# A change to a kernel

A Trainium2 kernel in raw Bass. Each change is traced through the code before it is run; then its result is given, and at the end why.

## The inputs

From the reference program:

~~~python
kernel_name = 'mk_decoder_preln_d1_seqx_r8_756cb6'
~~~

The reference program's inputs, by name, type and shape:

~~~text
x: float32 [4, 256, 256]
ctx_1024: float32 [4, 256, 128]
L0_attn_Wq: float32 [256, 2048]
L0_attn_Wk: float32 [256, 2048]
L0_attn_Wv: float32 [256, 2048]
L0_attn_Wb: float32 [256, 16]
L0_attn_bb: float32 [16]
L0_attn_Wg: float32 [256, 2048]
L0_attn_Wo: float32 [2048, 256]
L0_attn_qconv_w: float32 [2048, 4]
L0_attn_qconv_b: float32 [2048]
L0_attn_kconv_w: float32 [2048, 4]
L0_attn_kconv_b: float32 [2048]
L0_attn_qn_w: float32 [128]
L0_attn_qn_b: float32 [128]
L0_attn_kn_w: float32 [128]
L0_attn_kn_b: float32 [128]
L0_xattn_Wq: float32 [128, 128]
L0_xattn_bq: float32 [128]
L0_xattn_Wk: float32 [128, 128]
L0_xattn_bk: float32 [128]
L0_ffn_gate_weight: float32 [16, 256]
L0_ffn_e_score_correction_bias: float32 [16]
L0_ffn_gate_w: float32 [16, 128, 256]
L0_ffn_up_w: float32 [16, 128, 256]
L0_ffn_down_w: float32 [16, 256, 128]
L0_ffn_sh_gate_w: float32 [256, 256]
L0_ffn_sh_up_w: float32 [256, 256]
L0_ffn_sh_down_w: float32 [256, 256]
~~~

## The kernel

This version passes the check below. Parts that the changes do not touch are left out, as marked.

~~~python
import math
from contextlib import ExitStack
import concourse.bass as bass
from concourse import mybir
F32 = mybir.dt.float32
F32R = mybir.dt.float32r
I32 = mybir.dt.int32
ALU = mybir.AluOpType
ACT = mybir.ActivationFunctionType
AX = mybir.AxisListType
P = 128
B, L, D = 4, 256, 256
T = B * L
TT = T // P
KT = D // P
N = 512
NCH = T // N
BPC = N // L
H = 16
G = 4
NG = H // G
NP = H // 2
PW = 2 * P
RT = TT * 16
TAPS = 4
PRM = TAPS + 3
DW = L + P
E_ROUTED, E_SHARED = 16, 2
E_ALL = E_ROUTED + E_SHARED
EG = 4
EPG = E_ROUTED // EG
TOPK_GROUP, TOP_K = 2, 4
ROUTED_SCALE = 2.5
EPS = 1e-5
RSQRT_SEED = 1597463007.0
VERY_NEGATIVE = -3.0e38
C_HEAD = 10
def c_values(g, k):
    n = G * g + k if isinstance(g, int) else None
    if n is not None and n < 2:
        return 2 + 8 * n
    return g * (C_HEAD * G) + (C_HEAD * k - 2)
def c_project(g, k):
    last = isinstance(g, int) and G * g + k == H - 1
    return c_values(g, k) + (0 if last else 2)
def c_scores(g, k):
    first = isinstance(g, int) and G * g + k < 2
    return c_project(g, k) + (0 if first else 2)
def c_outputs(g, k):
    return c_scores(g, k) + B
def head(g, k):
    return (g + k // G if k // G else g), k % G
def has(g, k):
    return not isinstance(g, int) or 0 <= G * g + k < H
def units(g, k, per, more=0):
    return g * (G * per) + (k * per + more)
def uses(g, k, ring):
    return g * (G // ring) + (k // ring + 1)
class Steps:
    def __init__(self, eng, sem, body=0):
        self.eng, self.sem, self.n, self.g, self.body = eng, sem, 0, 0, body
    def did(self, ins):
        ins.then_inc(self.sem, 1)
        self.n += 1
        return self.n
    def after(self, n):
        if self.n and n:
            self.eng.wait_ge(self.sem, self.g * self.body + n)
    def enter(self, g):
        self.g, self.start = g, self.n
    def leave(self, rounds):
        assert self.n - self.start == self.body, (self.n - self.start, self.body)
        self.g, self.n = 0, self.n + self.body * (rounds - 1)
def decoder_layer(nc, x_in, ctx_in, xw_in, xb_in, wb_in, bb_in, w_in, prm_in, wv_in, wo_in,
                  rw_in, rb_in, ident_in, tie_in, out):
    obet_rows = nc.dram_tensor("obet_rows", [H, B * DW], F32).ap()
    route_rows = nc.dram_tensor("route_rows", [E_ROUTED, T], F32).ap()
    ctx = ExitStack()
    with ctx:
        def sb(name, cols, dt=F32, parts=P):
            return ctx.enter_context(nc.sbuf_tensor(name, [parts, cols], dt))
        def sem(name):
            return ctx.enter_context(nc.semaphore(name))
# ... lines 84 to 107 left out
        qk = sb("qk", 2 * T)
# ... lines 109 to 112 left out
        gated_hi = sb("gated_hi", G * T, F32R)
        gated_lo = sb("gated_lo", G * T, F32R)
# ... lines 115 to 140 left out
        more, same, before, tile_start = (raw[:, i * RT:(i + 1) * RT] for i in range(4))
# ... lines 142 to 150 left out
        def two(n, c):
            return slice(n % 2 * T + c * N, n % 2 * T + (c + 1) * N)
        def e_bank(n, c, j):
            return bank[6 + j] if isinstance(n, int) and n == 2 and c == 0 else e_ring[2 * c + j]
        def e_count(n, c):
            if isinstance(n, int) and n <= E_SHARED:
                return n + E_SHARED * c
            return n * NCH + (c + 1 - NCH)
        def weighted(n, c):
            if n <= E_SHARED:
                return prod[:, two(n, c)]
            o = n % 2 * 3 * T + c * N
            return gate[:, o:o + N]
        def early(n):
            return (wv_hi[:, 64:64 + 3 * D], wv_lo[:, 64:64 + 3 * D]) if n == 3 else (
                wo_hi[:, 0:3 * D], wo_lo[:, 0:3 * D])
        bank = [ctx.enter_context(nc.psum_tensor(f"bank{i}", [P, N], F32)) for i in range(8)]
        a_ring, t_ring, c_ring = bank[0:2], bank[2:6], bank[6:8]
        e_ring, y_acc = bank[0:4], bank[4:8]
        p_acc = bank[2:6]
        mix_acc = bank[4:8]
        energy = (bank[0], bank[1], bank[4], bank[7])
        att_units = (0, NCH, 1, NCH + 1)
        ld = {n: sem("ld_" + n) for n in
              ("const", "tie", "ctx", "beta", "router", "obet", "wo", "obet_rows", "route_rows", "out")}
        ld_x = [sem(f"ld_x{i}") for i in range(NCH)]
        ld_w = [sem(f"ld_w{i}") for i in range(2)]
        ld_down = [sem(f"ld_down{i}") for i in range(2)]
        ld_prm = [sem(f"ld_prm{i}") for i in range(G)]
        ld_wv = [sem(f"ld_wv{i}") for i in range(2)]
        ld_route = [sem(f"ld_route{i}") for i in range(2)]
        a_full, a_copied, gate_drained = sem("a_full"), sem("a_copied"), sem("gate_drained")
        t_full, t_drained = sem("t_full"), sem("t_drained")
        c_full, c_drained = sem("c_full"), sem("c_drained")
        w_hi_ready, w_lo_ready = sem("w_hi_ready"), sem("w_lo_ready")
        wv_hi_ready, wv_lo_ready = sem("wv_hi_ready"), sem("wv_lo_ready")
        down_hi_ready, down_lo_ready = sem("down_hi_ready"), sem("down_lo_ready")
        wo_hi_ready, wo_lo_ready = sem("wo_hi_ready"), sem("wo_lo_ready")
        gated_hi_ready, gated_lo_ready = sem("gated_hi_ready"), sem("gated_lo_ready")
        p_full, p_added = sem("p_full"), sem("p_added")
        taps_done, conv_done, silu_done = sem("taps_done"), sem("conv_done"), sem("silu_done")
        stats_ready, rstd_ready = sem("stats_ready"), sem("rstd_ready")
        decay_ready = sem("decay_ready")
        dve_step = sem("dve_step")
        ln_rstd, ln_norm_act, ln_norm_dve = sem("ln_rstd"), sem("ln_norm_act"), sem("ln_norm_dve")
        small_split = sem("small_split")
        ln_full, ln_out, ln_split = sem("ln_full"), sem("ln_out"), sem("ln_split")
        x_qk_full, x_qk_ready = sem("x_qk_full"), sem("x_qk_ready")
        x_energy, x_max, x_exp, x_recip = sem("x_energy"), sem("x_max"), sem("x_exp"), sem("x_recip")
# ... lines 200 to 214 left out
        def _(sp):
# ... lines 216 to 223 left out
            def load_weights(g, k):
                s = k % 2
                if not (isinstance(g, int) and G * g + k < 2):
                    sp.wait_ge(w_hi_ready, units(g, k, 1, -1))
                    sp.wait_ge(w_lo_ready, units(g, k, 1, -1))
                n = G * g + k
                sp.dma_start(w_raw[:, s * 3 * D:(s + 1) * 3 * D],
                             w_in[bass.ds(n, 1), :, :].rearrange("a p c -> (a p) c")).then_inc(ld_w[s], 16)
            def load_params(g, k):
                s = k % G
                if not (isinstance(g, int) and G * g + k < G):
                    sp.wait_ge(t_drained, units(g, k - G + 1, 8))
                n = G * g + k
                sp.dma_start(prm[:, s * 2 * PRM:(s + 1) * 2 * PRM],
                             prm_in[bass.ds(n, 1), :, :].rearrange("a p c -> (a p) c")).then_inc(ld_prm[s], 16)
            def load_obet(g, k):
                if not (isinstance(g, int) and G * g + k < 1):
                    sp.wait_ge(decay_ready, units(g, k, 1))
                n = G * g + k
                sp.dma_start(obet[:, :], obet_rows[bass.ds(n, 1), :].broadcast_to([P, B * DW])
                             ).then_inc(ld["obet"], 16)
            def load_values(pair, s):
                sp.dma_start(wv_raw[:, s * N:(s + 1) * N],
                             wv_in[bass.ds(pair, 1), :, :].rearrange("a p c -> (a p) c")).then_inc(ld_wv[s], 16)
            def load_projection(pair):
                if not (isinstance(pair, int) and pair == 0):
                    sp.wait_ge(wo_lo_ready, pair)
                sp.dma_start(wo_raw[:, :], wo_in[bass.ds(pair, 1), :, :].rearrange("a p c -> (a p) c")
                             ).then_inc(ld["wo"], 16)
# ... lines 253 to 285 left out
            def load_expert(n, s):
                m = n + (H - 1)
                sp.dma_start(w_raw[:, s * 3 * D:(s + 1) * 3 * D],
                             w_in[bass.ds(m, 1), :, :].rearrange("a p c -> (a p) c")).then_inc(ld_w[s], 16)
# ... lines 290 to 300 left out
            def load_route(e, s):
                if not (isinstance(e, int) and e < 2):
                    sp.wait_ge(e_weighted, e * NCH - NCH)
                sp.dma_start(wbc[:, s * T:(s + 1) * T],
                             route_rows[bass.ds(e, 1), :].broadcast_to([P, T])).then_inc(ld_route[s], 16)
            def load_gate_up(n, s):
                sp.wait_ge(w_lo_ready, n + (H - 2))
                m = n + (H - 1)
                sp.dma_start(w_raw[:, s * 3 * D:s * 3 * D + 2 * D],
                             w_in[bass.ds(m, 1), :, 0:2 * D].rearrange("a p c -> (a p) c")).then_inc(ld_w[s], 16)
            def load_down(n, s):
                sp.wait_ge(down_lo_ready, n - 6)
                m = n + (H - 1)
                sp.dma_start(w_raw[:, s * 3 * D + 2 * D:(s + 1) * 3 * D],
                             w_in[bass.ds(m, 1), :, 2 * D:3 * D].rearrange("a p c -> (a p) c")
                             ).then_inc(ld_down[s], 16)
# ... lines 317 to 329 left out
        def _(pool):
            def split_low(g, k):
                s = k % 2
                pool.wait_ge(w_hi_ready, units(g, k, 1, 1))
                if not (isinstance(g, int) and G * g + k < 2):
                    pool.wait_ge(a_full, units(g, k - 1, 6))
                w = slice(s * 3 * D, (s + 1) * 3 * D)
                nc.gpsimd.tensor_tensor(w_lo[:, w], w_raw[:, w], w_hi[:, w].bitcast(F32),
                                        ALU.subtract).then_inc(w_lo_ready, 1)
            def low_values(pair, s):
                w = slice(s * N, (s + 1) * N)
                pool.wait_ge(wv_hi_ready, pair + 1)
                nc.gpsimd.tensor_tensor(wv_lo[:, w], wv_raw[:, w], wv_hi[:, w].bitcast(F32),
                                        ALU.subtract).then_inc(wv_lo_ready, 1)
            def last_tap(g, k, some):
                for u in some:
                    pool.wait_ge(taps_done, units(g, k, 4, u + 1))
                    y = conv_of[k % 2][:, u * N:(u + 1) * N].rearrange("p (b t) -> p b t", b=BPC)[:, :, TAPS - 1:L]
                    r = tap0[:, u * N:(u + 1) * N].rearrange("p (b t) -> p b t", b=BPC)[:, :, 0:L - TAPS + 1]
                    nc.gpsimd.tensor_tensor(y, r, y, ALU.add).then_inc(conv_done, 1)
            def gated_low(g, k, c):
                cc = slice(k % G * T + c * N, k % G * T + (c + 1) * N)
                pool.wait_ge(gated_hi_ready, units(g, k, NCH, c + 1))
                nc.gpsimd.tensor_tensor(gated_lo[:, cc], gated[:, c * N:(c + 1) * N], gated_hi[:, cc].bitcast(F32),
                                        ALU.subtract).then_inc(gated_lo_ready, 1)
            def low_projection(pair, s):
                w = slice(s * 2 * D, (s + 1) * 2 * D)
                pool.wait_ge(wo_hi_ready, pair + 1)
                nc.gpsimd.tensor_tensor(wo_lo[:, w], wo_raw[:, :], wo_hi[:, w].bitcast(F32),
                                        ALU.subtract).then_inc(wo_lo_ready, 1)
            pool.wait_ge(ln_rstd, NCH)
            split_low(0, 0)
            low_values(0, 0)
            split_low(0, 1)
            last_tap(0, 0, range(2 * NCH))
            def low_shared(g, k):
                if k % 2:
                    if has(g, k):
                        low_projection(g * 2 + k // 2, k // 2 % 2)
                elif has(g, k + 2):
                    low_values(g * 2 + (k // 2 + 1), (k // 2 + 1) % 2)
            last_tap(0, 1, (0,))
            split_low(0, 2)
            def step(g, k):
                pool.wait_ge(rstd_ready, units(g, k, 1, 1))
                if has(g, k - 1):
                    gated_low(*head(g, k - 1), 0)
                if has(g, k + 1):
                    last_tap(*head(g, k + 1), (1,))
                    last_tap(*head(g, k + 1), (2,))
                low_shared(g, k)
                if has(g, k + 1):
                    last_tap(*head(g, k + 1), (3,))
                if has(g, k - 1):
                    gated_low(*head(g, k - 1), 1)
                if has(g, k + 2):
                    last_tap(*head(g, k + 2), (0,))
                if has(g, k + 1):
                    split_low(*head(g, k + 3))
            step(0, 0)
            step(0, 1)
            for g in range(NG - 1):
                for k in (2, 3):
                    step(g, k)
                for k in (0, 1):
                    step(g + 1, k)
            for k in (2, 3):
                step(NG - 1, k)
            def gate_up_low(n, s):
                w = slice(s * 3 * D, s * 3 * D + 2 * D)
                pool.wait_ge(w_hi_ready, n + H)
                nc.gpsimd.tensor_tensor(w_lo[:, w], w_raw[:, w], w_hi[:, w].bitcast(F32),
                                        ALU.subtract).then_inc(w_lo_ready, 1)
            def down_low(n, s):
                w = slice(s * 3 * D + 2 * D, (s + 1) * 3 * D)
                pool.wait_ge(down_hi_ready, n - 4)
                nc.gpsimd.tensor_tensor(w_lo[:, w], w_raw[:, w], w_hi[:, w].bitcast(F32),
                                        ALU.subtract).then_inc(down_lo_ready, 1)
            def early_low(n):
                hi, lo = early(n)
                s = 1 - n % 2
                pool.wait_ge(w_hi_ready, n + H)
                nc.gpsimd.tensor_tensor(lo, w_raw[:, s * 3 * D:(s + 1) * 3 * D], hi.bitcast(F32),
                                        ALU.subtract).then_inc(w_lo_ready, 1)
            def weigh(n, m, s, c):
                pool.wait_ge(u_prod, n * NCH + (c + 1 - NCH))
                if not (isinstance(n, int) and n < 5):
                    pool.wait_ge(e_hi, n * NCH + (c + 1 - 3 * NCH))
                    pool.wait_ge(e_lo, n * NCH + (c + 1 - 3 * NCH))
                nc.gpsimd.tensor_tensor(weighted(m, c), prod[:, two(m, c)],
                                        wbc[:, s * T + c * N:s * T + (c + 1) * N],
                                        ALU.mult).then_inc(e_weighted, 1)
            pool.wait_ge(ln_norm_dve, 2 * 3 * NCH)
            early_low(3)
            early_low(4)
            pool.wait_ge(r_ready, 1)
            gate_up_low(5, 0)
            gate_up_low(6, 1)
            def step(n, m, s, up=True, down=True):
                pool.wait_ge(ld_route[s], n * 8 - (1 + s) * 8)
                weigh(n, m, s, 0)
                if up:
                    gate_up_low(n + 1, 1 - s)
                weigh(n, m, s, 1)
                if down:
                    down_low(n, s)
# ... lines 436 to 445 left out
        def _(act):
            def half_norm(i, c):
                act.wait_ge(ln_rstd, NCH * i + c + 1)
                for t in (G * c, G * c + 1):
                    nc.scalar.activation(x_norm[:, t * D:(t + 1) * D], x[:, t * D:(t + 1) * D],
                                         ACT.Identity, scale=rstd[:, t:t + 1],
                                         bias=nmr[:, t:t + 1]).then_inc(ln_norm_act, 1)
            def half_out(i, c, dst):
                for kt in range(KT):
                    act.wait_ge(ln_full, (NCH * i + c) * KT + kt + 1)
                    nc.scalar.activation(dst[:, kt * T + c * N:kt * T + (c + 1) * N],
                                         bank[2 * c + kt][:, :], ACT.Copy).then_inc(ln_out, 1)
            def context_out(u):
                act.wait_ge(x_qk_full, u + 1)
                nc.scalar.activation(attT[:, u * N:(u + 1) * N], bank[4 + u][:, :], ACT.Identity,
                                     bias=xb[:, u // NCH:u // NCH + 1]).then_inc(x_qk_ready, 1)
            act.wait_ge(ld["beta"], 32)
            nc.scalar.activation(wb_hi, wb, ACT.Copy).then_inc(small_split, 1)
            def high(g, k):
                s = k % 2
                w = slice(s * 3 * D, (s + 1) * 3 * D)
                act.wait_ge(ld_w[s], uses(g, k, 2) * 16)
                if not (isinstance(g, int) and G * g + k < 2):
                    act.wait_ge(a_full, units(g, k - 1, 6))
                nc.scalar.activation(w_hi[:, w], w_raw[:, w], ACT.Copy).then_inc(w_hi_ready, 1)
            def high_values(g, k):
                s = (k // 2 + 1) % 2
                w = slice(s * N, (s + 1) * N)
                act.wait_ge(ld_wv[s], g * 16 + (16 if k == 0 else 32))
                if not (isinstance(g, int) and G * g + k < 2):
                    act.wait_ge(c_full, c_values(g, k - 2) + 2)
                nc.scalar.activation(wv_hi[:, w], wv_raw[:, w], ACT.Copy).then_inc(wv_hi_ready, 1)
            def first_taps(g, k, some):
                act.wait_ge(ld_prm[k % G], uses(g, k, G) * 16)
# ... lines 480 to 490 left out
            def gates(g, k, some):
                if isinstance(g, int) and G * g + k == 1:
                    act.wait_ge(ld["obet_rows"], 16)
                for c in some:
                    act.wait_ge(a_full, units(g, k, 6, 4 + c + 1))
                    if not (isinstance(g, int) and G * g + k < G - 1):
                        act.wait_ge(c_full, c_scores(g, k - G + 1) + B)
                    nc.scalar.activation(gate[:, (k % G) * T + c * N:(k % G) * T + (c + 1) * N],
                                         a_ring[c % 2][:, :], ACT.Silu).then_inc(gate_drained, 1)
            def silu(g, k, some):
                for u in some:
                    act.wait_ge(conv_done, units(g, k, 4, u + 1))
                    c = conv_of[k % 2][:, u * N:(u + 1) * N]
                    nc.scalar.activation(c, c, ACT.Silu).then_inc(silu_done, 1)
            def normalise(g, k, some):
                act.wait_ge(rstd_ready, units(g, k, 1, 1))
                for u in some:
                    act.wait_ge(t_full, units(g, k, 8, u + 1))
                    if not (isinstance(g, int) and G * g + k < 1):
                        act.wait_ge(t_full, units(g, k - 1, 8, 4 + u + 1))
                    for i in range(G):
                        t = u * G + i
                        ins = nc.scalar.activation(tok[:, t * P:(t + 1) * P], t_ring[u][:, i * P:(i + 1) * P],
                                                   ACT.Identity, scale=rstd[:, t:t + 1], bias=nmr[:, t:t + 1])
                    ins.then_inc(t_drained, 1)
            def affine(g, k, some):
                for u in some:
                    o = (k % G) * 2 * PRM + (u // NCH) * PRM + TAPS + 1
                    act.wait_ge(t_full, units(g, k, 8, 4 + u + 1))
                    if not (isinstance(g, int) and G * g + k < 1):
                        act.wait_ge(c_full, c_scores(g, k - 1) + B)
                    nc.scalar.activation(qk[:, u * N:(u + 1) * N], t_ring[u][:, :], ACT.Identity,
                                         scale=prm[:, o:o + 1], bias=prm[:, o + 1:o + 2]).then_inc(t_drained, 1)
            def gated_high(g, k, c):
                cc = slice(k % G * T + c * N, k % G * T + (c + 1) * N)
                act.wait_ge(c_drained, c_outputs(g, k) + (c + 1))
                nc.scalar.activation(gated_hi[:, cc], gated[:, c * N:(c + 1) * N],
                                     ACT.Copy).then_inc(gated_hi_ready, 1)
            def high_projection(pair, s):
                w = slice(s * 2 * D, (s + 1) * 2 * D)
                act.wait_ge(ld["wo"], pair * 16 + 16)
                nc.scalar.activation(wo_hi[:, w], wo_raw[:, :], ACT.Copy).then_inc(wo_hi_ready, 1)
            high(0, 0)
            act.wait_ge(ld_wv[0], 16)
            nc.scalar.activation(wv_hi[:, 0:N], wv_raw[:, 0:N], ACT.Copy).then_inc(wv_hi_ready, 1)
            context_out(0)
            context_out(1)
            for c in range(NCH):
                half_norm(0, c)
# ... lines 540 to 553 left out
            def shared_high(g, k):
                if k % 2:
                    high_projection(g * 2 + k // 2, k // 2)
                elif has(g, k + 2):
                    high_values(g, k)
            def context_exp(some):
                for t in some:
                    act.wait_ge(x_max, 2 * (t // 2) + 2)
                    nc.scalar.activation(att[:, t * L:(t + 1) * L],
                                         energy[t // 2][:, (t % 2) * L:(t % 2 + 1) * L], ACT.Exp,
                                         bias=small[:, t:t + 1],
                                         accum_out=small[:, TT + t:TT + t + 1]).then_inc(x_exp, 1)
            def context_soft(half):
                act.wait_ge(x_recip, half + 1)
                for t in range(half * G, (half + 1) * G):
                    nc.scalar.activation(att[:, t * L:(t + 1) * L], att[:, t * L:(t + 1) * L], ACT.Copy,
                                         scale=small[:, 2 * TT + t:2 * TT + t + 1]).then_inc(x_soft, 1)
            def context_att(half):
                for i, u in enumerate(att_units[2 * half:2 * half + 2], 2 * half):
                    act.wait_ge(x_attT_full, i + 1)
                    nc.scalar.activation(attT[:, u * N:(u + 1) * N], bank[i % 2][:, :],
                                         ACT.Copy).then_inc(x_attT_ready, 1)
            high(0, 2)
            silu(0, 1, (0,))
            first_taps(0, 1, (2,))
            first_taps(0, 1, (3,))
            def step(g, k):
                shared_high(g, k)
                normalise(g, k, (0,))
                normalise(g, k, (1,))
                normalise(g, k, (2,))
                normalise(g, k, (3,))
                affine(g, k, (0,))
                if has(g, k + 1):
                    gates(*head(g, k + 1), (0,))
                affine(g, k, (1,))
                if has(g, k + 1):
                    silu(*head(g, k + 1), (1,))
                    gates(*head(g, k + 1), (1,))
                affine(g, k, (2,))
                affine(g, k, (3,))
                if has(g, k + 1):
                    silu(*head(g, k + 1), (2,))
                    silu(*head(g, k + 1), (3,))
                if has(g, k + 2):
                    first_taps(*head(g, k + 2), (0,))
                if has(g, k - 1):
                    gated_high(*head(g, k - 1), 1)
                if has(g, k + 2):
                    first_taps(*head(g, k + 2), (1,))
                if has(g, k + 1):
                    high(*head(g, k + 3))
                if has(g, k + 2):
                    silu(*head(g, k + 2), (0,))
                    first_taps(*head(g, k + 2), (2,))
                    first_taps(*head(g, k + 2), (3,))
                if has(g, k + 1):
                    gated_high(g, k, 0)
            step(0, 0)
            step(0, 1)
            for g in range(NG - 1):
                for k in (2, 3):
                    step(g, k)
                for k in (0, 1):
                    step(g + 1, k)
            step(NG - 1, 2)
            g, k = NG - 1, 3
            shared_high(g, k)
            normalise(g, k, range(2 * NCH))
            affine(g, k, range(2 * NCH))
            gated_high(g, k - 1, 1)
            context_exp(range(G))
            def early_high(n):
                hi, _ = early(n)
                s = 1 - n % 2
                act.wait_ge(ld_w[s], n * 8 + (8 * (H - 1 - s) + 16))
                if n == 3:
                    act.wait_ge(c_full, c_values(NG - 1, 2) + 2)
                else:
                    act.wait_ge(p_full, TT // 2)
                nc.scalar.activation(hi, w_raw[:, s * 3 * D:(s + 1) * 3 * D], ACT.Copy).then_inc(w_hi_ready, 1)
            def gate_up_high(n, s):
                act.wait_ge(ld_w[s], n * 8 + (8 * (H - 1 - s) + 16))
                if isinstance(n, int) and n < 7:
                    act.wait_ge(e_full, (n - 4) * 4)
                else:
                    act.wait_ge(e_full, n * 4 - 8)
                w = slice(s * 3 * D, s * 3 * D + 2 * D)
                nc.scalar.activation(w_hi[:, w], w_raw[:, w], ACT.Copy).then_inc(w_hi_ready, 1)
            def down_high(n, s):
                if not (isinstance(n, int) and n < 7):
                    act.wait_ge(ld_down[s], n * 8 - (40 + 8 * s))
                act.wait_ge(e_down, n - 2)
                w = slice(s * 3 * D + 2 * D, (s + 1) * 3 * D)
                nc.scalar.activation(w_hi[:, w], w_raw[:, w], ACT.Copy).then_inc(down_hi_ready, 1)
            def gate_silu(n, m, chunks=range(NCH)):
                for c in chunks:
                    act.wait_ge(e_full, e_count(n, c) * 2 - 1)
                    if not (isinstance(n, int) and n < 3):
                        act.wait_ge(u_prod, e_count(n - 2, c))
                    nc.scalar.activation(silu_g[:, two(m, c)], e_bank(n, c, 0)[:, :], ACT.Silu).then_inc(g_silu, 1)
            def act_high(n, m, chunks=range(NCH)):
                for c in chunks:
                    if m <= E_SHARED:
                        act.wait_ge(u_prod, e_count(n, c))
                    else:
                        act.wait_ge(e_weighted, n * NCH + (c + 1 - 3 * NCH))
                        act.wait_ge(e_down, n - 2)
                    nc.scalar.activation(act_hi[:, two(m, c)], weighted(m, c), ACT.Copy).then_inc(e_hi, 1)
            act.wait_ge(ld["router"], 32)
            nc.scalar.activation(rw_hi, rw, ACT.Copy).then_inc(small_split, 1)
            context_soft(0)
            context_exp((4, 5))
# ... lines 667 to 683 left out
            def router_scores(c):
                act.wait_ge(r_full, c + 1)
                nc.scalar.activation(scoreT[:, c * N:(c + 1) * N], bank[4 + c][0:E_ROUTED, :],
                                     ACT.Sigmoid).then_inc(r_score, 1)
            router_scores(0)
            router_scores(1)
            act.wait_ge(r_tok_full, 1)
            nc.scalar.activation(score, bank[4][:, 0:TT * E_ROUTED], ACT.Copy).then_inc(r_tok_ready, 1)
            gate_silu(1, 1, (1,))
            act_high(1, 1, (1,))
# ... lines 694 to 698 left out
            for c in range(NCH):
                act.wait_ge(r_tr_full, c + 1)
                nc.scalar.activation(routeT[:, c * N:(c + 1) * N], e_ring[2 + c][0:E_ROUTED, :],
                                     ACT.Copy).then_inc(r_tr_ready, 1)
            def step(n, m, s, up=True):
                gate_silu(n, m)
                if up:
                    gate_up_high(n + 1, 1 - s)
                act_high(n, m)
                down_high(n, s)
# ... lines 709 to 721 left out
        def _(dve):
# ... lines 723 to 742 left out
                def square_times(factor):
                    steps.after(a)
                    b = steps.did(nc.vector.tensor_tensor(s_t[:, c], s_y[:, c], s_y[:, c], ALU.mult))
                    steps.after(b)
                    b = steps.did(nc.vector.scalar_tensor_tensor(
                        out=s_t[:, c], in0=s_t[:, c], scalar=factor / width, in1=s_var[:, c],
                        op0=ALU.mult, op1=ALU.mult))
                    steps.after(b)
# ... lines 751 to 767 left out
            def x_stats(t):
                return nc.vector.bn_stats(stats[:, 6 * t:6 * t + 6], x[:, t * D:(t + 1) * D])
            def half_norm(i, c):
                dve.wait_ge(ln_rstd, NCH * i + c + 1)
                for t in (G * c + 2, G * c + 3):
                    nc.vector.tensor_scalar(x_norm[:, t * D:(t + 1) * D], x[:, t * D:(t + 1) * D],
                                            rstd[:, t:t + 1], nmr[:, t:t + 1], ALU.mult,
                                            ALU.add).then_inc(ln_norm_dve, 1)
            def half_low(i, c):
                for kt in range(KT):
                    cc = slice(kt * T + c * N, kt * T + (c + 1) * N)
                    dve.wait_ge(ln_out, (NCH * i + c) * KT + kt + 1)
                    nc.vector.tensor_tensor(xT_lo[:, cc], bank[2 * c + kt][:, :], xT_hi[:, cc].bitcast(F32),
                                            ALU.subtract).then_inc(ln_split, 1)
            obet_zero = steps.did(nc.vector.memset(obetT, 0.0))
            a = steps.did(nc.vector.memset(dmask[:, :], 0.0))
# ... lines 784 to 799 left out
            dve.wait_ge(small_split, 1)
            nc.vector.tensor_tensor(wb_lo, wb, wb_hi.bitcast(F32), ALU.subtract).then_inc(b_lo_ready, 1)
            def context_max(e):
                dve.wait_ge(x_energy, e + 1)
                for t in (2 * e, 2 * e + 1):
                    nc.vector.tensor_reduce(small[:, t:t + 1], energy[e][:, (t % 2) * L:(t % 2 + 1) * L],
                                            op=ALU.max, axis=AX.X, negate=True).then_inc(x_max, 1)
            def context_recip(half):
                dve.wait_ge(x_exp, G * (half + 1))
                t = slice(G * half, G * (half + 1))
                nc.vector.reciprocal(small[:, 2 * TT:3 * TT][:, t], small[:, TT:2 * TT][:, t]).then_inc(x_recip, 1)
            bt_v = beta_tok[:, :].rearrange("p (t h) -> p t h", t=TT)
            def scale_values(at, h, s, units, first=0):
                for i, u in enumerate(units, first):
                    dve.wait_ge(c_full, at + (i + 1))
                    o = s * TT * PW + u * N
                    nc.vector.tensor_tensor(
                        values[:, o:o + N].rearrange("p (t h c) -> p t h c", t=2, h=2),
                        c_ring[i % 2][:, :].rearrange("p (t h c) -> p t h c", t=2, h=2),
                        bt_v[:, 2 * u:2 * u + 2, bass.ds(h, 2)].unsqueeze(3).broadcast_to([P, 2, 2, P]),
                        ALU.mult).then_inc(c_drained, 1)
            def head_decay(g, k):
                dve.wait_ge(ld["obet"], units(g, k, 16, 16))
                if not (isinstance(g, int) and G * g + k < 1):
                    dve.wait_ge(c_drained, c_scores(g, k - 1) + B)
                nc.vector.tensor_tensor_scan(decay[:, :], obet[:, :],
                                             dmask[:, :], 0.0, ALU.mult, ALU.add).then_inc(decay_ready, 1)
            def head_stats(g, k, some):
                for u in some:
                    dve.wait_ge(t_full, units(g, k, 8, u + 1))
                    for i in range(G):
                        t = u * G + i
                        ins = nc.vector.bn_stats(stats[:, 6 * t:6 * t + 6], t_ring[u][:, i * P:(i + 1) * P])
                    if u == 2 * NCH - 1:
                        ins.then_inc(stats_ready, 1)
            def head_factors(g, k):
                if not (isinstance(g, int) and G * g + k < 1):
                    dve.wait_ge(t_drained, units(g, k - 1, 8, 4))
                dve.wait_ge(stats_ready, units(g, k, 1, 1))
                norm_factors(2 * TT, P).then_inc(rstd_ready, 1)
# ... lines 840 to 853 left out
            def decayed(g, k, some):
                dve.wait_ge(decay_ready, units(g, k, 1, 1))
                for b in some:
                    dve.wait_ge(c_full, c_scores(g, k) + (b + 1))
                    bb_ = slice(b * DW, (b + 1) * DW)
                    nc.vector.tensor_tensor(probs[:, bb_], c_ring[b % 2][:, 0:DW], decay[:, bb_],
                                            ALU.mult).then_inc(c_drained, 1)
            def gated_out(g, k, c):
                dve.wait_ge(gate_drained, units(g, k, NCH, NCH))
                dve.wait_ge(c_full, c_outputs(g, k) + (c + 1))
                if not (isinstance(g, int) and G * g + k < 1):
                    dve.wait_ge(gated_lo_ready, units(g, k, NCH, c - 1))
                nc.vector.tensor_tensor(gated[:, c * N:(c + 1) * N], c_ring[c % 2][:, :],
                                        gate[:, k * T + c * N:k * T + (c + 1) * N],
                                        ALU.mult).then_inc(c_drained, 1)
            def add_projection(at, i, u):
                dve.wait_ge(c_full, at + (i + 1))
                xs = x[:, u * N:(u + 1) * N]
                nc.vector.tensor_tensor(xs, c_ring[u % 2][:, :], xs, ALU.add).then_inc(c_drained, 1)
            taps(0, 0, 0)
            taps(0, 0, 1)
# ... lines 875 to 891 left out
            def scale_unit(g, k, i):
                scale_values(c_values(g, k), g * G + (k + k % 2), (k + 1) // 2 % 2, (2 - 2 * (k % 2) + i,), i)
            def add_unit(g, k, i):
                add_projection(c_project(g, k), i, 2 * (k % 2) + i)
# ... lines 896 to 943 left out
            def add_stats(us, full, banks, drained):
                for u in us:
                    dve.wait_ge(full, u + 1)
                    xs = x[:, u * N:(u + 1) * N]
                    nc.vector.tensor_tensor(xs, banks[u][:, :], xs, ALU.add).then_inc(drained, 1)
                for t in range(2 * us[0], 2 * us[-1] + 2):
                    dve.wait_ge(drained, t // 2 + 1)
                    ins = x_stats(t)
                steps.after(steps.did(ins))
            def norm_half(i, c):
                norm_factors(G, D, G * c).then_inc(ln_rstd, 1)
                half_norm(i, c)
# ... lines 956 to 965 left out
            dve.wait_ge(small_split, 2)
            nc.vector.tensor_tensor(rw_lo, rw, rw_hi.bitcast(F32), ALU.subtract).then_inc(r_lo_ready, 1)
            add_stats((0, 1), x_mix_full, mix_acc, x_mixed)
            norm_half(2, 0)
# ... lines 970 to 973 left out
            def u_times(n, m, chunks=range(NCH)):
                for c in chunks:
                    dve.wait_ge(e_full, e_count(n, c) * 2)
                    dve.wait_ge(g_silu, e_count(n, c))
                    if not (isinstance(n, int) and n < 5):
                        dve.wait_ge(e_weighted, n * NCH + (c + 1 - 5 * NCH))
                    elif n > E_SHARED:
                        dve.wait_ge(e_hi, (n - 3) * NCH + c + 1)
                        dve.wait_ge(e_lo, (n - 3) * NCH + c + 1)
                    nc.vector.tensor_tensor(prod[:, two(m, c)], e_bank(n, c, 1)[:, :], silu_g[:, two(m, c)],
                                            ALU.mult).then_inc(u_prod, 1)
            def act_low(n, m, chunks=range(NCH)):
                for c in chunks:
                    dve.wait_ge(e_hi, n * NCH + (c + 1 - NCH))
                    nc.vector.tensor_tensor(act_lo[:, two(m, c)], weighted(m, c),
                                            act_hi[:, two(m, c)].bitcast(F32),
                                            ALU.subtract).then_inc(e_lo, 1)
            u_times(1, 1, (0,))
            half_low(2, 1)
            u_times(2, 2, (0,))
            def by_tile(ap):
                return ap.rearrange("p (t e) -> p t e", t=TT)
            def spread(ap, n):
                return ap.unsqueeze(2).broadcast_to([P, TT, n])
            def op(*instructions):
                steps.after(steps.did(instructions[-1]))
# ... lines 1000 to 1077 left out
        def _(pe):
            def mm(o, l, r, start, stop):
                return nc.tensor.matmul(o, l, r, start=start, stop=stop)
            def mm3(o, l_hi, l_lo, r_hi, r_lo, start, stop, loose=False):
                nc.tensor.matmul(o, l_hi, r_lo, start=start, stop=False, skip_group_check=loose)
                nc.tensor.matmul(o, l_lo, r_hi, start=False, stop=False, skip_group_check=loose)
                return nc.tensor.matmul(o, l_hi, r_hi, start=False, stop=stop, skip_group_check=loose)
            def half_transpose(i, c):
                pe.wait_ge(ln_norm_act, 2 * (NCH * i + c + 1))
                pe.wait_ge(ln_norm_dve, 2 * (NCH * i + c + 1))
                for kt in range(KT):
                    for j in range(G):
                        t = c * G + j
                        ins = nc.tensor.transpose(bank[2 * c + kt][:, j * P:(j + 1) * P],
                                                  x_norm[:, t * D + kt * P:t * D + (kt + 1) * P], ident[:, :])
                    ins.then_inc(ln_full, 1)
            def context_qk(u):
                pe.wait_ge(ld["ctx"], 48)
                s, c = divmod(u, NCH)
                mm(bank[4 + u][:, :], xw[:, s * P:(s + 1) * P], ctxT[:, c * N:(c + 1) * N],
                   True, True).then_inc(x_qk_full, 1)
            context_qk(0)
            context_qk(1)
# ... lines 1101 to 1105 left out
            def energies(b):
                if b < 2:
                    pe.wait_ge(gate_drained, NCH * (H - 1) + b + 1)
                elif b == 2:
                    pe.wait_ge(t_drained, 8 * (H - 1) + 4 + 3)
                else:
                    pe.wait_ge(c_drained, c_outputs(NG - 1, G - 1) + 2)
                for t in (2 * b, 2 * b + 1):
                    ins = mm(energy[b][:, (t % 2) * L:(t % 2 + 1) * L], qctx[:, t * P:(t + 1) * P],
                             kctx[:, b * L:(b + 1) * L], True, True)
                ins.then_inc(x_energy, 1)
# ... lines 1117 to 1130 left out
            def beta_logits():
                pe.wait_ge(b_lo_ready, 1)
                for c in range(NCH):
                    for kt in range(KT):
                        w = slice(kt * H, (kt + 1) * H)
                        ins = mm3(bank[2 + c][0:H, :], wb_hi[:, w], wb_lo[:, w],
                                  xs_(xT_hi, kt, c * N, (c + 1) * N), xs_(xT_lo, kt, c * N, (c + 1) * N),
                                  kt == 0, kt == KT - 1)
                    ins.then_inc(b_full, 1)
            def beta_tokens():
                pe.wait_ge(b_ready, NCH)
                for t in range(TT):
                    ins = nc.tensor.transpose(bank[2][:, t * H:(t + 1) * H], betaT[:, t * P:(t + 1) * P],
                                              ident[0:H, 0:H])
                ins.then_inc(b_tok_full, 1)
            def xs_(t_, kt, a, b):
                return t_[:, kt * T + a:kt * T + b]
            def values_of(at, s, units, split, first=0):
                pe.wait_ge(wv_lo_ready, split)
                for i, u in enumerate(units, first):
# ... lines 1151 to 1159 left out
                    ins.then_inc(c_full, 1)
            def project_in(g, k, what, chunks=range(NCH)):
                s = k % 2
                if what == 0:
                    pe.wait_ge(w_lo_ready, units(g, k, 1, 1))
                for c in chunks:
                    u = what * NCH + c
                    if u >= 2:
                        pe.wait_ge(taps_done, units(g, k, 4, u - 1))
                    elif not (isinstance(g, int) and G * g + k < 1):
                        pe.wait_ge(gate_drained, units(g, k - 1, NCH, u + 1))
                    for kt in range(KT):
                        o = s * 3 * D + what * D + kt * P
                        ins = mm3(a_ring[c % 2][:, :], w_hi[:, o:o + P], w_lo[:, o:o + P],
                                  xs_(xT_hi, kt, c * N, (c + 1) * N), xs_(xT_lo, kt, c * N, (c + 1) * N),
                                  kt == 0, kt == KT - 1)
                    ins.then_inc(a_full, 1)
            def to_tokens(g, k, some):
                for u in some:
                    pe.wait_ge(silu_done, units(g, k, 4, u + 1))
                    if not (isinstance(g, int) and G * g + k < 1):
                        pe.wait_ge(t_drained, units(g, k, 8, u - 3))
                    for i in range(G):
                        t = u * G + i
                        ins = nc.tensor.transpose(t_ring[u][:, i * P:(i + 1) * P],
                                                  conv_of[k % 2][:, t * P:(t + 1) * P],
                                                  ident[:, :])
                    ins.then_inc(t_full, 1)
            def to_features(g, k, some):
                for u in some:
                    pe.wait_ge(t_drained, units(g, k, 8, u + 1))
                    for i in range(G):
                        t = u * G + i
                        ins = nc.tensor.transpose(t_ring[u][:, i * P:(i + 1) * P], tok[:, t * P:(t + 1) * P],
                                                  ident[:, :])
                    ins.then_inc(t_full, 1)
            def scores(g, k, some):
                for b in some:
                    pe.wait_ge(t_drained, units(g, k, 8, 7 + b // BPC))
                    pe.wait_ge(c_drained, c_scores(g, k) + (b - 1))
                    q0, k0 = b * L, T + b * L
                    mm(c_ring[b % 2][:, 0:L], qk[:, k0:k0 + P], qk[:, q0:q0 + L], True, True)
                    mm(c_ring[b % 2][:, L:DW], qk[:, k0 + P:k0 + L], qk[:, q0 + P:q0 + L],
                       True, True).then_inc(c_full, 1)
            def outputs(g, k, some):
                for c in some:
                    pe.wait_ge(c_drained, c_outputs(g, k) + (c - 1))
                    for i in range(BPC):
                        b = c * BPC + i
                        v = (k // 2) * TT * PW + 2 * b * PW + (k % 2) * P
                        v0, v1 = values[:, v:v + P], values[:, v + PW:v + PW + P]
                        o = c_ring[c % 2]
                        mm(o[:, i * L:(i + 1) * L], v0, probs[:, b * DW:b * DW + L], True, False)
                        ins = mm(o[:, i * L + P:(i + 1) * L], v1, probs[:, b * DW + L:(b + 1) * DW], False, True)
                    ins.then_inc(c_full, 1)
            def project_out(g, k, some):
                s = (k // 2 + 1) % 2
# ... lines 1217 to 1228 left out
            def project_last(h, u):
# ... lines 1230 to 1232 left out
                else:
                    pe.wait_ge(wo_lo_ready, NP)
                    pe.wait_ge(gated_lo_ready, NCH * (H - 2) + u // 2 + 1)
                    pe.wait_ge(t_drained, 8 * (H - 1) + 4 + u + 1)
                    if u == 2:
                        pe.wait_ge(x_exp, 6)
# ... lines 1239 to 1263 left out
            def values_unit(g, k, i):
                values_of(c_values(g, k), (k + 1) // 2 % 2, (2 - 2 * (k % 2) + i,), g * 2 + ((k + 1) // 2 + 1), i)
            project_in(0, 1, 1, (0,))
            project_in(0, 1, 1, (1,))
            def step(g, k):
# ... lines 1269 to 1274 left out
                to_features(g, k, (1,))
                if has(g, k + 1):
                    project_in(*head(g, k + 1), 2, (0,))
                if has(g, k - 2):
                    project_out(g, k, (1,))
                to_features(g, k, (2,))
                if has(g, k + 1):
                    project_in(*head(g, k + 1), 2, (1,))
                to_features(g, k, (3,))
                if has(g, k + 1):
                    to_tokens(*head(g, k + 1), (0,))
                if has(g, k + 2):
                    project_in(*head(g, k + 2), 0, (0,))
                if has(g, k + 1):
                    to_tokens(*head(g, k + 1), (1,))
                scores(g, k, (0,))
                scores(g, k, (1,))
                if has(g, k + 1):
                    to_tokens(*head(g, k + 1), (2,))
                scores(g, k, (2,))
                if has(g, k + 2):
                    project_in(*head(g, k + 2), 0, (1,))
                scores(g, k, (3,))
                if has(g, k + 1):
                    to_tokens(*head(g, k + 1), (3,))
                outputs(g, k, (0,))
                if has(g, k + 2):
                    project_in(*head(g, k + 2), 1, (0,))
                    project_in(*head(g, k + 2), 1, (1,))
                outputs(g, k, (1,))
            step(0, 0)
            step(0, 1)
            for g in range(NG - 1):
                for k in (2, 3):
                    step(g, k)
                for k in (0, 1):
                    step(g + 1, k)
            step(NG - 1, 2)
            g, k = NG - 1, 3
            energies(0)
            project_out(g, k, (0,))
# ... lines 1316 to 1355 left out
            def router_logits(c):
                pe.wait_ge(r_lo_ready, 1)
                for kt in range(KT):
                    w = slice(kt * H, (kt + 1) * H)
                    ins = mm3(bank[4 + c][0:E_ROUTED, :], rw_hi[:, w], rw_lo[:, w],
                              xs_(xT_hi, kt, c * N, (c + 1) * N), xs_(xT_lo, kt, c * N, (c + 1) * N),
                              kt == 0, kt == KT - 1)
                ins.then_inc(r_full, 1)
            def gate_up(n, s, parts=((0, 0), (0, 1), (1, 0), (1, 1))):
# ... lines 1365 to 1368 left out
                for c, j in parts:
                    if isinstance(n, int) and n == 2 and c == 0:
                        pe.wait_ge(x_mixed, TT // 2)
                    elif not (isinstance(n, int) and n == 1):
                        pe.wait_ge(g_silu if j == 0 else u_prod, e_count(n - 1, c))
                    for kt in range(KT):
                        o = j * D + kt * P
# ... lines 1376 to 1441 left out
def kernel(**inputs):
# ... lines 1443 to 1446 left out
    def tiles(w):
        return w.reshape(KT, P, -1).transpose(1, 0, 2)
    def tokens(v):
        return v.reshape(TT, P, D).transpose(1, 0, 2).reshape(P, TT * D)
# ... lines 1451 to 1461 left out
    def up(w):
        return w.reshape(-1, P, KT, P).transpose(0, 3, 2, 1).reshape(-1, P, D)
# ... lines 1464 to 1484 left out
    args = [nc.dram_tensor(k, v.shape, mybir.dt.from_np(v.dtype), kind="ExternalInput").ap()
            for k, v in arrays.items()]
    out = nc.dram_tensor("out_x", [P, TT * D], F32, kind="ExternalOutput").ap()
# ... lines 1488 to 1492 left out
~~~

## The check

Each version is built for the chip and then run in the instruction-level simulator with its race detector on. The run must end, and the outputs must be finite and agree with the reference within bounds. A version can fail by a data race, a semaphore race, a deadlock, NaN or inf, wrong values, a read of memory that it has not written, or a refusal by the build. The simulator fills memory that was never written with NaN and refuses most reads of bytes that still belong to an earlier tile.

## Change 1, to the kernel above

~~~diff
--- before.py
+++ after.py
@@ -164,6 +164,11 @@
         def early(n):
             return (wv_hi[:, 64:64 + 3 * D], wv_lo[:, 64:64 + 3 * D]) if n == 3 else (
                 wo_hi[:, 0:3 * D], wo_lo[:, 0:3 * D])
+        def split_q(hi, k):
+            return (gated_hi if hi else gated_lo)[:, k % G * T:(k % G + 1) * T]
+        def split_k(hi, k):
+            o = (k + 1) % G * T
+            return (gated_hi if hi else gated_lo)[:, o:o + N]
         bank = [ctx.enter_context(nc.psum_tensor(f"bank{i}", [P, N], F32)) for i in range(8)]
         a_ring, t_ring, c_ring = bank[0:2], bank[2:6], bank[6:8]
         e_ring, y_acc = bank[0:4], bank[4:8]
@@ -181,6 +186,8 @@
         ld_route = [sem(f"ld_route{i}") for i in range(2)]
         a_full, a_copied, gate_drained = sem("a_full"), sem("a_copied"), sem("gate_drained")
         t_full, t_drained = sem("t_full"), sem("t_drained")
+        q_hi_ready, k_hi_ready = sem("q_hi_ready"), sem("k_hi_ready")
+        q_lo_ready, k_lo_ready = sem("q_lo_ready"), sem("k_lo_ready")
         c_full, c_drained = sem("c_full"), sem("c_drained")
         w_hi_ready, w_lo_ready = sem("w_hi_ready"), sem("w_lo_ready")
         wv_hi_ready, wv_lo_ready = sem("wv_hi_ready"), sem("wv_lo_ready")
@@ -361,6 +368,18 @@
             split_low(0, 0)
             low_values(0, 0)
             split_low(0, 1)
+            def low_q(g, k, u):
+                pool.wait_ge(q_hi_ready, units(g, k, NCH, u + 1))
+                nc.gpsimd.tensor_tensor(split_q(False, k)[:, u * N:(u + 1) * N], qk[:, u * N:(u + 1) * N],
+                                        split_q(True, k)[:, u * N:(u + 1) * N].bitcast(F32),
+                                        ALU.subtract).then_inc(q_lo_ready, 1)
+            def low_k(g, k):
+                pool.wait_ge(k_hi_ready, units(g, k, 1, 1))
+                nc.gpsimd.tensor_tensor(
+                    split_k(False, k).rearrange("p (b t) -> p b t", b=B),
+                    qk[:, T:2 * T].rearrange("p (b t) -> p b t", b=B)[:, :, 0:P],
+                    split_k(True, k).bitcast(F32).rearrange("p (b t) -> p b t", b=B),
+                    ALU.subtract).then_inc(k_lo_ready, 1)
             last_tap(0, 0, range(2 * NCH))
             def low_shared(g, k):
                 if k % 2:
@@ -380,6 +399,9 @@
                 low_shared(g, k)
                 if has(g, k + 1):
                     last_tap(*head(g, k + 1), (3,))
+                low_q(g, k, 0)
+                low_k(g, k)
+                low_q(g, k, 1)
                 if has(g, k - 1):
                     gated_low(*head(g, k - 1), 1)
                 if has(g, k + 2):
@@ -521,6 +543,15 @@
                         act.wait_ge(c_full, c_scores(g, k - 1) + B)
                     nc.scalar.activation(qk[:, u * N:(u + 1) * N], t_ring[u][:, :], ACT.Identity,
                                          scale=prm[:, o:o + 1], bias=prm[:, o + 1:o + 2]).then_inc(t_drained, 1)
+            def high_q(g, k, u):
+                act.wait_ge(t_drained, units(g, k, 8, 4 + u + 1))
+                nc.scalar.activation(split_q(True, k)[:, u * N:(u + 1) * N], qk[:, u * N:(u + 1) * N],
+                                     ACT.Copy).then_inc(q_hi_ready, 1)
+            def high_k(g, k):
+                act.wait_ge(t_drained, units(g, k, 8, 8))
+                nc.scalar.activation(split_k(True, k).rearrange("p (b t) -> p b t", b=B),
+                                     qk[:, T:2 * T].rearrange("p (b t) -> p b t", b=B)[:, :, 0:P],
+                                     ACT.Copy).then_inc(k_hi_ready, 1)
             def gated_high(g, k, c):
                 cc = slice(k % G * T + c * N, k % G * T + (c + 1) * N)
                 act.wait_ge(c_drained, c_outputs(g, k) + (c + 1))
@@ -587,11 +618,14 @@
                 if has(g, k + 1):
                     gates(*head(g, k + 1), (0,))
                 affine(g, k, (1,))
+                high_q(g, k, 0)
                 if has(g, k + 1):
                     silu(*head(g, k + 1), (1,))
                     gates(*head(g, k + 1), (1,))
                 affine(g, k, (2,))
                 affine(g, k, (3,))
+                high_k(g, k)
+                high_q(g, k, 1)
                 if has(g, k + 1):
                     silu(*head(g, k + 1), (2,))
                     silu(*head(g, k + 1), (3,))
@@ -620,7 +654,11 @@
             g, k = NG - 1, 3
             shared_high(g, k)
             normalise(g, k, range(2 * NCH))
-            affine(g, k, range(2 * NCH))
+            affine(g, k, (0, 1))
+            high_q(g, k, 0)
+            affine(g, k, (2, 3))
+            high_k(g, k)
+            high_q(g, k, 1)
             gated_high(g, k - 1, 1)
             context_exp(range(G))
             def early_high(n):
@@ -1195,10 +1233,13 @@
                     ins.then_inc(t_full, 1)
             def scores(g, k, some):
                 for b in some:
-                    pe.wait_ge(t_drained, units(g, k, 8, 7 + b // BPC))
+                    pe.wait_ge(k_lo_ready, units(g, k, 1, 1))
+                    pe.wait_ge(q_lo_ready, units(g, k, NCH, 1 + b // BPC))
                     pe.wait_ge(c_drained, c_scores(g, k) + (b - 1))
                     q0, k0 = b * L, T + b * L
-                    mm(c_ring[b % 2][:, 0:L], qk[:, k0:k0 + P], qk[:, q0:q0 + L], True, True)
+                    kk, qq = slice(b * P, (b + 1) * P), slice(q0, q0 + L)
+                    mm3(c_ring[b % 2][:, 0:L], split_k(True, k)[:, kk], split_k(False, k)[:, kk],
+                        split_q(True, k)[:, qq], split_q(False, k)[:, qq], True, True)
                     mm(c_ring[b % 2][:, L:DW], qk[:, k0 + P:k0 + L], qk[:, q0 + P:q0 + L],
                        True, True).then_inc(c_full, 1)
             def outputs(g, k, some):
@@ -1287,16 +1328,16 @@
                     project_in(*head(g, k + 2), 0, (0,))
                 if has(g, k + 1):
                     to_tokens(*head(g, k + 1), (1,))
+                if has(g, k + 2):
+                    project_in(*head(g, k + 2), 0, (1,))
                 scores(g, k, (0,))
                 scores(g, k, (1,))
                 if has(g, k + 1):
                     to_tokens(*head(g, k + 1), (2,))
                 scores(g, k, (2,))
-                if has(g, k + 2):
-                    project_in(*head(g, k + 2), 0, (1,))
+                if has(g, k + 1):
+                    to_tokens(*head(g, k + 1), (3,))
                 scores(g, k, (3,))
-                if has(g, k + 1):
-                    to_tokens(*head(g, k + 1), (3,))
                 outputs(g, k, (0,))
                 if has(g, k + 2):
                     project_in(*head(g, k + 2), 1, (0,))
~~~

### Trace

1. Hunks in order.
 - `split_q`/`split_k`: views in `gated_hi`/`gated_lo`. Q of head k takes slot k%4 (1024 columns); K takes the first N=512 columns of slot (k+1)%4.
 - Four semaphores: `q_hi_ready`, `k_hi_ready`, `q_lo_ready`, `k_lo_ready`.
 - Pool: `low_q`, `low_k` defined, then called in `step` after `last_tap(k+1,3)` and before `gated_low(k-1,1)`.
 - ACT: `high_q`, `high_k` defined, then called after `affine` 1 and `affine` 3, and in the unrolled step 15.
 - PE: `scores` waits on the lo semaphores and uses `mm3` for columns 0:L of `c_ring`; the L:DW part keeps fp32 `qk`.
 - PE order: `project_in(k+2,0,(1,))` moves before `scores` 0, and `to_tokens(k+1,3)` before `scores` 3.

2. Shapes and values. B*P = 4*128 = 512 = N, so `split_k` viewed as "p (b t)" with b=4 has t=128, matching `[:, :, 0:P]` of the 256-wide batches of `qk[:, T:2T]`. Slice `b*P:(b+1)*P` is the old `qk[:, k0:k0+P]`; `qq` is the old q slice of 256 columns. The sum hi·lo + lo·hi + hi·hi is the form that the other projections use. The contraction and output ranges are unchanged.

3. Operand legality. ACT writes F32R with Copy. Pool subtracts SBUF from SBUF into SBUF and touches no PSUM. Nothing grows in SBUF. In the bank, `mm3` opens with start=True and closes with stop=True before the second product starts. The Trainium skill's PSUM page says `first_mm` clears bits over the bank, not data, so the finished columns 0:256 survive the second start, which covers disjoint columns.

4. Semaphore values. `q_hi_ready` and `q_lo_ready` gain 2 per head, the k ones 1. Head 0: `scores` b=0,1 wait k_lo 1, q_lo 1; b=2,3 wait q_lo 2. Head 5: k_lo 6, q_lo 11 then 12. Head 15: k_lo 16, q_lo 31 and 32. Each semaphore has one incrementing engine, in its program order. Each wait is met by exactly the intended increment.

5. Does PE still know that fp32 `qk` is complete after the `t_drained` wait is gone? `low_k` waits `k_hi_ready`, and `high_k` waits `t_drained` 8n+8, which includes all four `affine` units. `k_lo_ready` therefore carries the order to PE. `high_q` u waits 8n+5+u, the increment of the affine that writes those 512 columns, so the ACT read-after-write has its own semaphore.

6. Can `affine` of the next head overwrite `qk` while Pool reads it? `affine(k+1)` waits `c_full` at `c_scores(k)+B`. `scores` b=3 follows q_lo 2n+2 and k_lo n+1, so all three Pool reads are over.

7. Do the splits destroy gated values still to be projected? `project_out` is partly left out. `add_unit` places step k's results at units `2*(k%2)+i`, and a unit is 256 tokens, so even steps consume tokens 0–511 and odd steps 512–1023 of the preceding pair. Slots 0,1 are read in steps 2,3 and slots 2,3 in steps 4,5.
 - Step 4: Q to slot 0, K to slot 1 first half; readers ran in steps 2,3.
 - Step 5: Q to slot 1; K to slot 2 columns 0–511. Slot 2 still serves step 5, but only columns 512–1023; its first half was read in step 4.
 - Step 6: Q slot 2, K slot 3; readers in 4,5.
 - Step 7: Q slot 3; K slot 0 first half, read in step 6, while step 7 reads the second half.
 - Step 15 repeats step 7; of the split slots `project_last` then needs head 14, slot 2, untouched by its K.

8. What orders those reads before the ACT write? `high_q`/`high_k` of step n come after affines that wait `t_full` from that step's `to_features`, issued after every PE instruction of step n-1. The skill's TensorE page says MATMULs start and complete in program order, so the previous step's `project_out` is finished. Pool inherits this through `q_hi_ready` and `k_hi_ready`.

9. Overlap among the new tenants. K of head n sits in slot n+1, first half; Q of head n+1 replaces it. `high_q(n+1,0)` follows `affine(n+1,0)`, which waits for all four scores of n. `gated_high(n,c)` replaces Q after `c_drained` at `c_outputs+c+1`, which follows the scores; `gated_low` follows `gated_hi_ready`. At step n, `gated_low(n-1,·)` touches slot n-1, distinct from n and n+1.

10. Deadlock: can Pool reach `low_k` in time? It first needs `last_tap(k+1,3)`, hence `taps_done(k+1)` 4. DVE's `step` is left out. However, `project_in(k+1,2,(1,))` has u=5 and waits `taps_done` 4 of head k+1, before PE's scores of k both before and after the change. DVE therefore already delivers that tap without needing scores of k. `first_taps(k+1,3)` belongs to ACT's step k-1.

11. Does delaying `gated_low(k-1,1)` behind `low_q(k,1)` close a loop? It already needed `gated_high(k-1,1)`, which ACT issues after `affine` 3 of step k. The added `high_k` and `high_q` wait only on ACT's own `t_drained`. Any consumer thus already depended on affine 3. `last_tap(k+2,0)` and `split_low(k+3)` come behind it as earlier.

12. The moved `project_in(k+2,0,(1,))` has u=1 and waits `gate_drained` 2(k+1)+2. `gates(k+1,1)` on ACT follows affine 1, `high_q` 0 and `silu(k+1,1)`; the latter needs `last_tap(k+1,1)`, ahead of Pool's new work. Its weights come from `split_low(k+2)` in Pool step k-1. No scores of k are required. `a_full` order is unchanged, since no other `project_in` lies between.

13. The moved `to_tokens(k+1,3)` waits `silu_done` 4 of head k+1 and `t_drained` 8(k+1), which is affine 3 of k. `silu(k+1,3)` follows `high_q(k,1)` on ACT and needs `last_tap(k+1,3)`, issued before `low_q` on Pool. The scores are not involved. `t_full` order is unchanged.

14. Step 15. ACT does affine 0,1, `high_q` 0, affine 2,3, `high_k`, `high_q` 1, then `gated_high(14,1)`. Pool does `gated_low(14,0)`, `low_projection`, the three low splits, then `gated_low(14,1)`. `project_last` u=0 wants count 29, the first of these; u=2 wants 30, which already followed affine 3. PE's remaining order is left out.

15. Early aliasing. Slots 0–3 are now written earlier in steps 0–2. The visible guard for early scratch is the `obet_rows` wait in `gates`, which concerns `gate`. The other buffer definitions are left out, so nothing is asserted about them.

16. Weighing. No fault follows from the printed lines. The riskiest access is K of heads 3, 5, 7, ... in a slot whose second half is still being projected; the half split by `2 * (k % 2) + i` and the `t_full` wait inside `affine` close it. The residue is the left-out last step and buffer definitions. The forecast is a pass.

Verdict before the run: it passes the check (chance of passing: 83 in 100).

### Result

The version passed the check. It also gave the right result on a Trainium2 chip.

## Why change 1 passed

A near version failed with a data race:

~~~text
RaceCondition: Single-core race (core 0)
READ(qk) without proper synchronization with prior op WRITE(qk) which is Activation instruction #60, but this READ is only synchronized with Activation instructions through #51.
Prior Instruction I-1002 : ACT Activation wait:S[t_full]>=5 out=[dt.float32@qk_set:[[2048, 128], [1, 512]]] in=[dt.float32@bank2_set:[[512, 128], [1, 512]], dt.float32@prm_set+6:[[56, 128], [1, 1]], dt.float32@prm_set+5:[[56, 128], [1, 1]], 0] func=ActivationFunctionType.Identity  update:S[t_drained]++1
[cut]
~~~

From that version to this one:

~~~diff
--- before.py
+++ after.py
@@ -544,8 +544,10 @@
                     nc.scalar.activation(qk[:, u * N:(u + 1) * N], t_ring[u][:, :], ACT.Identity,
                                          scale=prm[:, o:o + 1], bias=prm[:, o + 1:o + 2]).then_inc(t_drained, 1)
-            def high_q(k, u):
+            def high_q(g, k, u):
+                act.wait_ge(t_drained, units(g, k, 8, 4 + u + 1))
                 nc.scalar.activation(split_q(True, k)[:, u * N:(u + 1) * N], qk[:, u * N:(u + 1) * N],
                                      ACT.Copy).then_inc(q_hi_ready, 1)
-            def high_k(k):
+            def high_k(g, k):
+                act.wait_ge(t_drained, units(g, k, 8, 8))
                 nc.scalar.activation(split_k(True, k).rearrange("p (b t) -> p b t", b=B),
                                      qk[:, T:2 * T].rearrange("p (b t) -> p b t", b=B)[:, :, 0:P],
@@ -617,5 +619,5 @@
                     gates(*head(g, k + 1), (0,))
                 affine(g, k, (1,))
-                high_q(k, 0)
+                high_q(g, k, 0)
                 if has(g, k + 1):
                     silu(*head(g, k + 1), (1,))
@@ -623,6 +625,6 @@
                 affine(g, k, (2,))
                 affine(g, k, (3,))
-                high_k(k)
-                high_q(k, 1)
+                high_k(g, k)
+                high_q(g, k, 1)
                 if has(g, k + 1):
                     silu(*head(g, k + 1), (2,))
@@ -654,8 +656,8 @@
             normalise(g, k, range(2 * NCH))
             affine(g, k, (0, 1))
-            high_q(k, 0)
+            high_q(g, k, 0)
             affine(g, k, (2, 3))
-            high_k(k)
-            high_q(k, 1)
+            high_k(g, k)
+            high_q(g, k, 1)
             gated_high(g, k - 1, 1)
             context_exp(range(G))
~~~

The easiest place to break is the new same-engine read of `qk`. In `step`, `affine(g, k, (1,))` is followed directly by `high_q(g, k, 0)`, which reads on ACT the `qk` columns that `affine(g, k, (0,))` wrote on ACT shortly before; `high_k`, directly after `affine(g, k, (3,))`, reads columns that units 2 and 3 wrote. The race detector does not take queue order as ordering such a read after the write. The Bass rules say same-engine waits are often required. The Trainium skill's VectorE page measures stale same-engine reads there and says AWS's compiler treats such a pair as needing a semaphore.

The closing lines are `act.wait_ge(t_drained, units(g, k, 8, 4 + u + 1))` and, in `high_k`, `units(g, k, 8, 8)`. Each head adds 8 to `t_drained`, so head 0 waits for 5, 6 and 8.

The near version lacked only these two waits. Its message names the write: I-1002, waiting `S[t_full]>=5`, output 512 columns of `qk`, which is `affine` of head 0, unit 0. The reader is cut off; it is likely `high_q` of head 0, unit 0, synchronized only through #51 and not #60.

PE lost its own `t_drained` wait in `scores`. It inherits the order through `k_lo_ready`, then `k_hi_ready`, then `high_k`'s wait for 8.

The trace in hindsight. The forecast was right. Step 5 decided it: it matched each `high_q` wait, 8n+5+u, to the affine that wrote the columns, noted that this same-engine read has its own semaphore, and followed the order to PE. Step 16 called the K slot the riskiest access, whereas the near run broke at the step 5 pair. Steps 7, 10, 14 and 15 rested partly on left-out lines: `project_out`, the DVE `step`, the last PE step and the buffer definitions. The simulator pass settles those doubts for the checked run; the separate chip run gave the right result.

To carry over. When a new instruction on ACT, DVE or Pool reads a buffer that the same engine has just written, check that a wait which covers that write (here `t_drained` at that write's count or a later one) or an explicit drain stands between them, and that consumers whose own wait was removed inherit that order.
